# Two convolutional linear-attention blocks on 16 images of 128 channels

A Trainium2 kernel in raw Bass, and a series of changes to it. Each change is traced through the code, then its result is given.

The kernel runs two blocks over eight image pairs; each block projects to 384 q, k and v channels, convolves them (3x3 in block 0, 5x5 in block 1) and applies linear attention. A block's convolution is 24 sets of two 8-channel groups. For set `n`, GpSimd's `band` and ScalarE's `edges` fill one of four `tband` slots, TensorE multiplies `cin` by that band into a pair of PSUM banks, and VectorE's `conv_out` transposes the result into `cpos`. Block 0 gives each set its own bank pair with `conv`; block 1 puts two sets in one pair with `conv_two_sets`. The semaphores `s_tn`, `s_tb`, `s_grp` and `s_ce` count finished inner bands, complete bands, convolved sets and emptied sets, and order the four engines.

## The inputs

The reference program's inputs, by name, type and shape:

~~~text
x: float32 [16, 128, 16, 16]
L0_conv_g_norm: float32 [128]
L0_conv_q_w1: float32 [128, 128]
L0_conv_q_dw: float32 [128, 1, 3, 3]
L0_conv_k_w1: float32 [128, 128]
L0_conv_k_dw: float32 [128, 1, 3, 3]
L0_conv_v_w1: float32 [128, 128]
L0_conv_v_dw: float32 [128, 1, 3, 3]
L0_conv_out_w: float32 [128, 128]
L0_conv_g_out: float32 [128]
L1_conv_w_qkv: float32 [384, 128]
L1_conv_w_dw: float32 [384, 1, 5, 5]
L1_conv_w_pw: float32 [384, 8, 1, 1]
L1_conv_w_proj: float32 [128, 256]
L1_conv_bn_gamma: float32 [128]
L1_conv_bn_beta: float32 [128]
L1_conv_bn_mean: float32 [128]
L1_conv_bn_var: float32 [128]
~~~

## The kernel

This version passes the check below. Parts that the changes do not touch are left out, as marked.

~~~python
from contextlib import ExitStack
import concourse.bass as bass
from concourse import mybir
F32 = mybir.dt.float32
F32R = mybir.dt.float32r
I32 = mybir.dt.int32
ALU = mybir.AluOpType
ACT = mybir.ActivationFunctionType
AX = mybir.AxisListType
P = 128
C = 128
B, HH, WW = 16, 16, 16
NPOS = HH * WW
PAIRS = B // 2
PC = 2 * NPOS
XL, XH = 4, 4
CG = 8
NG = 3 * C // CG
GT = C // CG
NQ = 4
QC = C // NQ
NS = NG // 2
TS = GT // 2
HC = C // 2
UC = NS * CG
US = 256
CHUNK = 8
NC = NS // CHUNK
XQ = 4
QN = B * HH // XQ
GR = (0, 0), (0, 1), (1, 0), (1, 1)
VARIANT = 1, 0, 0, 2
HD0 = 16
HD1 = 8
NH1 = C // HD1
K0, K1 = 3, 5
PITCH = 8
PAD = 16
FRONT1 = 11
X_BANKS = 0, 1, 3
SETS_AHEAD = 2
GN1 = ((0, 2, 8), (2, 5, 10), (5, 8, 13))
KV_AT = 320
TSLOTS = 4
EPS = 1e-5
ATT_EPS = 1e-15
RSQRT_MAGIC = 1595932665.0
N0, N1 = -0.703952253, 0.703952253 * 2.38924456
H0, H1, H2 = 0.375, -1.25, 1.875
def conv_blocks_kernel(nc, x, g_norm, q_w1, q_dw, k_w1, k_dw, v_w1, v_dw, out_w, g_out,
                       w_qkv, w_dw, w_pw, w_proj, bn_gamma, bn_beta, bn_mean, bn_var, out):
    ctx = ExitStack()
    with ctx:
        def sb(name, shape, dt=F32):
            return ctx.enter_context(nc.sbuf_tensor(name, shape, dt))
        def sem(name):
            return ctx.enter_context(nc.semaphore(name))
# ... lines 58 to 60 left out
        cpos0 = sb("cpos0", [P, PAIRS * XL * C])
        tband = sb("tband", [P, TSLOTS, K1 * 3 * QC])
        taps = sb("taps", [P, NS * K1 * PITCH])
        ring_v = sb("ring_v", [P, 2, 2, XL * NQ, QC + 1])
        ctxm = sb("ctxm", [P, 2, 2, C + NH1])
        n0, n1 = (2 * PAD + NG * ks * PITCH for ks in (K0, K1))
        zrow0 = cpos0[0:CG, 0:n0]
        zrow1 = xres[0:CG].rearrange("p i n -> p (i n)")[:, 0:n1]
        dwst1 = cpos0[0:CG, n0:n0 + NG * K1 * K1]
        dwst0 = cpos0[0:CG, n0 + NG * K1 * K1:n0 + NG * (K1 * K1 + K0 * K0)]
        rows0 = nc.dram_tensor("tap_rows0", (CG, n0), F32).ap()
        rows1 = nc.dram_tensor("tap_rows1", (CG, n1), F32).ap()
# ... lines 73 to 113 left out
        with nc.sbuf_tensor("cin", [P, NC, XH, XQ, CHUNK, QN], F32) as cin:
# ... lines 115 to 120 left out
        banks = ctx.enter_context(nc.psum_tensor("bank", [P, 8, 512], F32))
# ... lines 122 to 202 left out
        def tile(t, xl):
            return t[:, xl * P:(xl + 1) * P]
        def image(t, b):
            return t.rearrange("p (n y b) -> p n y b", b=2, y=HH)[:, :, :, b]
        def image3(t, b):
            return t.rearrange("p (l h y b) -> p l h y b", l=XL, h=XH, b=2)[:, :, :, :, b]
        def natural(t):
            return t.rearrange("p (y h l) -> p l h y", h=XH, l=XL)
        def over_quarters(t):
            return t.unsqueeze(1).broadcast_to([P, NQ, QC])
        def by_quarter(t):
            return t.rearrange("p (h e) -> p h e", h=NQ)
        def quad(n):
            return slice(QC * n, QC * (n + 1))
        def heads_q(n):
            return cpos[0][:, :, :, quad(n)].rearrange("p i x (h d) -> p (i x) h d", d=HD0)
        def over_heads(t, n):
            return t[:, n].unsqueeze(3).broadcast_to([P, PAIRS * XL, 2, HD0])
        def half(n):
            return slice(HC * n, HC * (n + 1))
        def kv_sums(n):
            t = bank[6][:, KV_AT:KV_AT + 2 * (QC + 1)] if n < PAIRS else bank[4][:, 0:2 * (QC + 1)]
            return t.rearrange("p (b c) -> p b c", b=2)
        def unit(n):
            return banks[:, 2 * n:2 * n + 2, :].rearrange("p b n -> p (b n)").rearrange("p (l z) -> p l z", l=XL)
        def blocks(t):
            return t.rearrange("p (x c) -> p x c", c=QC)
        def odd_quads(queue, g, r, to, q, done):
            frm = to - 1 if r == 0 else (to + 1) % XH
            queue.dma_start(cin[quad(2 * g + r), :, to, q], cin[quad(2 * g + 1 - r), :, frm, q]).then_inc(done, 16)
        def both_odd_quads(queue, g, r, c):
            to, frm = (cin[quad(2 * g + n), c, :, XQ - 1] for n in (r, 1 - r))
            queue.dma_start(to[:, 1:4:2], frm[:, 2::-2] if r else frm[:, 0:3:2]).then_inc(s_db[c], 16)
        @block.sync
        def _(sp):
            for n in range(4):
                sp.dma_start(xin[:, n * 1024:(n + 1) * 1024].rearrange("p (b n) -> p b n", b=4),
                             x[4 * n:4 * n + 4].rearrange("b c h w -> c b (h w)")).then_inc(s_x[n], 16)
# ... lines 241 to 244 left out
            def spread(rows, ks, done):
                size = NS * ks * PITCH
                for g in range(2):
                    for r in range(2):
                        for l in range(XL):
                            o = PAD + g * size + ks // 2 - 2 - l + 4 * (1 - r)
                            at = QC * (2 * g + r) + CG * l
                            sp.dma_start(taps[at:at + CG, 0:size], rows[:, o:o + size]).then_inc(done, 16)
            def odd_quads_of_block(b):
                for q in range(XQ - 1):
                    sp.wait_ge(s_cin, 2 * PAIRS * b + 4 * (q + 1))
                    for to in (1, 3):
# ... lines 257 to 279 left out
        def _(pool):
            g = nc.gpsimd
            links = [0]
            def link(ins):
                links[0] += 1
                ins.then_inc(s_pool, 1)
                pool.wait_ge(s_pool, links[0])
            g.memset(mean4[:, :], 1.0 / 4)
# ... lines 288 to 290 left out
            def block_diagonal(m, w):
                mw = m[:, :].rearrange("p (n w) -> p n w", w=w)
                link(g.affine_select(out=mw, in_=mw, compare_op=ALU.is_ge, fill=0.0, base=0,
                                     pattern=[[-w, P // w], [0, w]], channel_multiplier=1))
                return g.affine_select(out=mw, in_=mw, compare_op=ALU.is_ge, fill=0.0, base=w - 1,
                                       pattern=[[w, P // w], [0, w]], channel_multiplier=-1)
# ... lines 297 to 325 left out
            def band(n, ks, weight):
                if n >= TSLOTS:
                    pool.wait_ge(s_grp, n - TSLOTS + 1)
                src = taps[:, 0:NS * ks * PITCH].rearrange("p (s k n) -> p s k n", s=NS, k=ks)[:, n % NS]
                dst = tband[:, n % TSLOTS, 0:ks * 3 * QC].rearrange("p (k v z) -> p k v z", k=ks, v=3)[:, :, 0]
                g.tensor_tensor(out=dst.rearrange("p k (x o) -> p k x o", o=CG),
                                in0=src[:, :, 0:XL].unsqueeze(3).broadcast_to([P, ks, XL, CG]),
                                in1=weight.unsqueeze(1).unsqueeze(1).broadcast_to([P, ks, XL, CG]),
                                op=ALU.mult).then_inc(s_tn, 1)
            def band0(n):
                band(n, K0, mask_c[:, :])
            def band1(n):
                band(NS + n, K1, pw[:, n, :])
            def q_shift(n):
                pool.wait_ge(s_qm, n + 1)
                g.tensor_tensor(out=heads_q(n), in0=heads_q(n), in1=over_heads(qmax, n),
                                op=ALU.subtract).then_inc(s_qs, 1)
            def q_scale(n):
                pool.wait_ge(s_qr, n + 1)
                g.tensor_tensor(out=heads_q(n), in0=heads_q(n), in1=over_heads(qsum, n),
                                op=ALU.mult).then_inc(s_qn, 1)
# ... lines 347 to 356 left out
            def mask_v(i, ready, values=None):
                values = blocks(cpos[2][:, i].rearrange("p x c -> p (x c)")) if values is None else blocks(values)
                for b in range(2):
                    last = g.tensor_scalar(ring_v[:, i % 2, b, :, 0:QC], values, mask_b[:, b:b + 1], 1.0,
                                           ALU.mult, ALU.mult)
                last.then_inc(ready, 1)
            pool.wait_ge(s_ce, NS)
            for step in range(PAIRS + 4):
                if step < PAIRS:
# ... lines 366 to 370 left out
            for i in range(PAIRS):
                pool.wait_ge(s_vr, 2 * (i + 1))
                pool.wait_ge(s_cx, PAIRS) if i < 2 else pool.wait_ge(s_kv, i - 1)
                mask_v(i, s_v1, ring_b[:, i % 2, :])
                if i == 2:
# ... lines 376 to 379 left out
            for n in range(TSLOTS, NS):
                band1(n)
            pool.wait_ge(s_ce, 2 * NS)
            for i in range(1, PAIRS):
                pool.wait_ge(s_kv, PAIRS + i - 1)
                mask_v(i, s_v1)
        @block.scalar
        def _(act):
# ... lines 388 to 391 left out
            for t, w in enumerate((q_dw, k_dw, v_dw)):
                n = GT * K0 * K0
                act.dma_start(dwst0[:, t * n:(t + 1) * n].rearrange("c (g k) -> c g k", g=GT),
                              w.rearrange("(g c) a h w -> c g (a h w)", c=CG)).then_inc(s_dw, 16)
            act.dma_start(dwst1.rearrange("c (g k) -> c g k", g=NG),
                          w_dw.rearrange("(g c) a h w -> c g (a h w)", c=CG)).then_inc(s_dw, 16)
            act.dma_start(staging[:, 4 * C:7 * C].rearrange("p (t c) -> p t c", t=3),
                          w_qkv.rearrange("(t p) c -> p t c", t=3)).then_inc(s_w, 16)
# ... lines 400 to 408 left out
            a.mul(owt[:, :], bank[0][:, 3 * C:4 * C], 0.5).then_inc(s_wte, 1)
            def normed(n, src, dst):
                act.wait_ge(s_ln, n + 1)
                for xl in range(XL):
                    last = a.activation(tile(dst, xl), tile(src, xl), ACT.Identity,
                                        scale=ln_s[:, n % 2, xl:xl + 1], bias=ln_b[:, n % 2, xl:xl + 1])
                last.then_inc(s_nrm, 1)
            def xg(i):
                if i >= 2:
                    act.wait_ge(s_xgt, i - 1)
                for b in range(2 if i else 1):
                    n = 2 * i + b
                    last = a.activation(image3(ring_a[:, i % 2, :], b), natural(xin[:, n * NPOS:(n + 1) * NPOS]),
                                        ACT.Identity, scale=gn_s[:, n:n + 1], bias=gn_b[:, n:n + 1])
                last.then_inc(s_xg, 1)
            def front_normed(i):
                if i >= 2:
                    act.wait_ge(s_nrm_t, i - 1)
                normed(i, bank[X_BANKS[i % 3]][:, :], ring_b[:, i % 2, :])
            def xn(i):
                act.wait_ge(s_nrm_t, i + 1)
                if i >= 2:
                    act.wait_ge(s_qkv, 2 * (i - 1))
                a.copy(ring_c[:, i % 2, :], bank[2][:, :]).then_inc(s_xn, 1)
# ... lines 433 to 443 left out
            def last_odd_quads(b):
                act.wait_ge(s_cin, 2 * PAIRS * (b + 1))
                for r in range(2):
                    both_odd_quads(act, 1, r, 0)
            def edges(n, ks):
                act.wait_ge(s_tn, n + 1)
                dst = tband[:, n % TSLOTS, 0:ks * 3 * QC].rearrange("p (k v z) -> p k v z", k=ks, v=3)
                for e in range(2):
                    last = a.activation(dst[:, :, 1 + e], dst[:, :, 0], ACT.Copy, scale=row_edge[:, e:e + 1])
                last.then_inc(s_tb, 1)
            act.wait_ge(s_mask, 1)
            for n in range(TSLOTS):
# ... lines 456 to 466 left out
            def residual(i):
                for b in range(2):
                    last = a.copy(image3(xres[:, i, :], b),
                                  natural(xin[:, (2 * i + b) * NPOS:(2 * i + b + 1) * NPOS]))
                last.then_inc(s_xp, 1)
# ... lines 472 to 490 left out
            def q_out(i):
                if i >= 2:
                    act.wait_ge(s_o, i - 1)
                a.copy(ring_b[:, i % 2, :], bank[1][:, :]).then_inc(s_qc, 1)
            def k_out(i):
                act.wait_ge(s_kt, i + 1)
                if i >= 2:
                    act.wait_ge(s_cx, i - 1)
                a.copy(ring_c[:, i % 2, :], bank[2][:, :]).then_inc(s_kp, 1)
            def tanh(i):
                act.wait_ge(s_o, i + 1)
                if i >= 2:
                    act.wait_ge(s_pr, i - 1)
                a.activation(ring_d[:, i % 2, :], bank[4][:, :], ACT.Tanh, scale=0.5).then_inc(s_th, 1)
            def z_normed(i):
                if i >= 2:
                    act.wait_ge(s_zt, i - 1)
                normed(PAIRS + i, bank[5 + i % 2][:, :], ring_e[:, i % 2, :])
            def xg1(i):
                act.wait_ge(s_gn, 3 + [i < i1 for i0, i1, _ in GN1].index(True))
                act.wait_ge(s_kt, PAIRS) if i < 2 else act.wait_ge(s_qkv, 2 * (PAIRS + i - 1))
                if i >= 2:
                    act.wait_ge(s_qp, i - 1)
# ... lines 514 to 518 left out
            def front1(i):
                act.wait_ge(s_cx, PAIRS) if i < 2 else act.wait_ge(s_kv, i - 1)
                act.wait_ge(s_o, PAIRS) if i < 2 else act.wait_ge(s_v1, i - 1)
                for n in range(2):
                    act.wait_ge(s_cin, 2 * (PAIRS + i) + n + 1)
                    at = slice(n * PC // 2, (n + 1) * PC // 2)
                    ps = unit(n)
                    a.activation(ring_c[:, i % 2, at].rearrange("p (l c) -> p l c", l=XL),
                                 ps[:, :, HC:2 * HC], ACT.Relu)
                    a.copy(ring_b[:, i % 2, at].rearrange("p (l c) -> p l c", l=XL),
                           ps[:, :, 2 * HC:3 * HC]).then_inc(s_vr, 1)
            def raw_q_out(i):
                act.wait_ge(s_qp, i + 1)
                act.wait_ge(s_pr, PAIRS) if i < 2 else act.wait_ge(s_num, i - 1)
                a.activation(ring_d[:, i % 2, :].rearrange("p (b n y) -> p b n y", b=2, y=HH),
                             bank[4][:, :].rearrange("p (n y b) -> p b n y", b=2, y=HH), ACT.Relu).then_inc(s_q1, 1)
            def q_out1(n):
                act.wait_ge(s_qt1, n + 1)
                act.wait_ge(s_num, PAIRS + n - 1)
                to = ring_d[:, n % 2, :].rearrange("p (b l h y) -> p b l h y", b=2, l=XL, h=XH)
                frm = bank[3][:, :].rearrange("p (l h y b) -> p b l h y", l=XL, h=XH, b=2)
                for b in range(2):
                    a.activation(to[:, b, :, 0:2], frm[:, b, :, 0:2], ACT.Relu)
                    last = a.activation(to[:, b, :, 2:4], frm[:, b, :, 3:1:-1], ACT.Relu)
                last.then_inc(s_qc1, 1)
            def half_out(i):
                act.wait_ge(s_ot, i + 1)
                a.copy(half0[:, i, :], bank[7][:, :]).then_inc(s_half, 1)
            for step in range(FRONT1 + PAIRS + 4):
                if 0 <= step - 3 < PAIRS:
                    tanh(step - 3)
                if 0 <= step - 1 < PAIRS:
                    q_out(step - 1)
                if 0 <= step - 5 < PAIRS:
                    z_normed(step - 5)
                if 0 <= step - 1 < PAIRS:
                    k_out(step - 1)
                if step < PAIRS:
                    k_exp(step)
                n = step - FRONT1
                if 0 <= n + 1 < PAIRS:
                    xg1(n + 1)
                if 0 <= n - 4 < PAIRS:
                    half_out(n - 4)
                if 0 <= n < PAIRS:
                    front1(n)
                    raw_q_out(n)
                if n == PAIRS - 1:
                    last_odd_quads(1)
                if 0 <= n - 4 < TSLOTS:
                    edges(NS + n - 4, K1)
            def k_relu(i):
                if i == 0:
                    act.wait_ge(s_ce, NS + 2 * TS)
                k = cpos[1][:, i].rearrange("p x c -> p (x c)")
                a.activation(k, k, ACT.Relu).then_inc(s_k1, 1)
            for n in range(TSLOTS, NS):
                edges(NS + n, K1)
                if n >= 2 * TS + TSLOTS:
                    k_relu(n - 2 * TS - TSLOTS)
            for i in range(PAIRS - TSLOTS, PAIRS):
                k_relu(i)
            for i in range(PAIRS):
                last = a.activation(xres[:, i, :], xres[:, i, :], ACT.Identity, bias=bn_bias[:, :])
            last.then_inc(s_xb, 1)
            def half1_out(i):
                act.wait_ge(s_ot, PAIRS + i + 1)
                if i >= 2:
                    act.wait_ge(s_fin, i - 1)
                a.copy(half1[:, i % 2, :], bank[7][:, :]).then_inc(s_half, 1)
            act.wait_ge(s_grp, 2 * NS)
            for step in range(PAIRS + 3):
                if 0 <= step - 2 < PAIRS:
# ... lines 592 to 595 left out
        def _(dve):
            v = nc.vector
            links = [0]
            def link(ins, meanwhile=None):
                links[0] += 1
                n = links[0]
                ins.then_inc(s_chain, 1)
                if meanwhile:
                    meanwhile.pop(0)()
                dve.wait_ge(s_chain, n)
            def rsqrt(dst, var, n, work=None):
                w, y, t = newt[:, 0, 0:n], newt[:, 1, 0:n], newt[:, 2, 0:n]
                link(v.tensor_scalar(w, var, EPS, None, ALU.add), work)
# ... lines 609 to 645 left out
            def fold_batchnorm():
                dve.wait_ge(s_w, 16 * 8)
                for t in range(3):
                    v.tensor_copy(pwrep[:, t], pwst[:, t, :].unsqueeze(1).broadcast_to([P, WW, CG]))
                rsqrt(bn_inv[:, :], vecs[:, 5:6], 1)
                link(v.tensor_tensor(bn_bias[:, :], bn_inv[:, :], vecs[:, 2:3], ALU.mult))
                v.tensor_scalar(wst[9].rearrange("p (g s e) -> p g s e", g=2, e=HD1),
                                wst[7].rearrange("p (s g e) -> p g s e", g=2, e=HD1), bn_bias[:, :], None, ALU.mult)
                v.tensor_scalar(wst[8], wst[8], bn_bias[:, :], None, ALU.mult).then_inc(s_bnw, 1)
                link(v.tensor_tensor(bn_inv[:, :], bn_bias[:, :], vecs[:, 4:5], ALU.mult))
                v.tensor_tensor(bn_bias[:, :], vecs[:, 3:4], bn_inv[:, :], ALU.subtract)
            def gn_aggregate(c, b0, n):
                for b in range(b0, b0 + n):
                    last = v.bn_aggr(gmv[:, b, :], gstats[:, b, :])
                last.then_inc(s_gnv, 1)
            def gn_variance(c, b0, n, ps):
                m, d = gtmp[:, 0, 0:n], gtmp[:, 1, 0:n]
                dve.wait_ge(s_gnp, 2 * c + 1)
                dve.wait_ge(s_gnv, 2 * c + 1)
                link(v.tensor_copy(m, ps[:, 0:n]))
                link(v.tensor_tensor(d, gmv[:, b0:b0 + n, 0], m, ALU.subtract))
                link(v.tensor_tensor(d, d, d, ALU.mult))
                v.tensor_tensor(gmv[:, b0:b0 + n, 1], gmv[:, b0:b0 + n, 1], d, ALU.add).then_inc(s_gnv, 1)
            def gn_scale(c, b0, n, ps, work=None):
                dve.wait_ge(s_gnp, 2 * c + 2)
                link(v.tensor_copy(gtmp[:, 2, 0:n], ps[:, B:B + n]))
                rsqrt(gn_s[:, b0:b0 + n], gtmp[:, 2, 0:n], n, work)
                v.scalar_tensor_tensor(out=gn_b[:, b0:b0 + n], in0=gtmp[:, 0, 0:n], scalar=-1.0,
                                       in1=gn_s[:, b0:b0 + n], op0=ALU.mult, op1=ALU.mult).then_inc(s_gn, 1)
            def tile_stats(n, src, xl):
                if xl == 0:
                    if n >= 1:
                        dve.wait_ge(s_lmv, n)
                    dve.wait_ge(s_xgt, n + 1) if n < PAIRS else dve.wait_ge(s_pr, n - PAIRS + 1)
                return v.bn_stats(lstats[:, xl, :], tile(src, xl))
            def moments(n, src, work, begun=0):
                for xl in range(begun, XL):
                    last = tile_stats(n, src, xl)
# ... lines 684 to 691 left out
            def conv_in(n, i, ps):
                o = i % 2 * QN // 2
                v.transpose(cin[:, :, 2 * n, i // 2, :, o:o + QN // 2],
                            ps[:, :, 0:UC].rearrange("p l (s c) -> p s l c", c=CG)).then_inc(s_cin, 1)
            def x_stats(b0, b1):
                for b in range(b0, b1):
                    if b % 4 == 0:
                        dve.wait_ge(s_x[b // 4], 16)
                    last = v.bn_stats(gstats[:, b, :], xin[:, b * NPOS:(b + 1) * NPOS])
                return last
# ... lines 702 to 712 left out
                    def convert(n, i=step - 3):
                        dve.wait_ge(s_qkv, 2 * i + n + 1)
                        conv_in(n, i, unit(2 + n))
# ... lines 716 to 720 left out
                if step == 0:
                    link(x_stats(B // 2, B))
                    gn_aggregate(1, B // 2, B // 2)
                if step == 1:
                    gn_variance(1, B // 2, B // 2, bank[7])
                if step == 2:
                    gn_scale(1, B // 2, B // 2, bank[7])
                    dve.wait_ge(s_ident, 1)
                    small_masks()
                    fold_batchnorm()
            def conv_out(n):
                dve.wait_ge(s_grp, n + 1)
                for q in range(2 if n < NS else 0):
                    g = 2 * (n % TS) + q
                    last = v.transpose(cpos[n % NS // TS][:, :, :, g * CG:(g + 1) * CG],
                                       bank[2 * (n % 4) + q][:, 0:B * HH])
                for q in range(2 if n >= NS else 0):
                    g = 2 * (n % TS) + q
                    for x in range(2):
                        last = v.transpose(cpos[n % NS // TS][half(x), :, :, g * CG:(g + 1) * CG],
                                           bank[2 * (n // 2 % 4) + q][half(n % 2), x * B * HH:(x + 1) * B * HH])
                last.then_inc(s_ce, 1)
            def q_max(n):
                dve.wait_ge(s_ce, 2 * n + 2)
                v.tensor_reduce(qmax[:, n], heads_q(n), op=ALU.max, axis=AX.X).then_inc(s_qm, 1)
            def q_sum(n):
                dve.wait_ge(s_qe, n + 1)
                link(v.tensor_reduce(qsum[:, n], heads_q(n), op=ALU.add, axis=AX.X))
                v.reciprocal(qsum[:, n], qsum[:, n]).then_inc(s_qr, 1)
            def k_max(i):
                dve.wait_ge(s_kq, i + 1)
                v.tensor_reduce(kneg[:, 2 * i:2 * i + 2],
                                bank[0][:, :].rearrange("p (n y b) -> p b n y", b=2, y=HH),
                                op=ALU.max, axis=AX.XY, negate=True).then_inc(s_kn, 1)
            dve.wait_ge(s_r0, 16)
            dve.wait_ge(s_r1, 16)
            for n in range(NS):
                conv_out(n)
                if n % 2 == 1 and n // 2 < NQ:
                    q_max(n // 2)
                m = n - 9
                if m >= 0 and m % 2 == 0 and m // 2 < NQ:
                    q_sum(m // 2)
            k_max(0)
# ... lines 765 to 776 left out
            def silu(i):
                dve.wait_ge(s_th, i + 1)
                v.scalar_tensor_tensor(out=ring_d[:, i % 2, :], in0=ring_d[:, i % 2, :], scalar=1.0,
                                       in1=bank[4][:, :], op0=ALU.add, op1=ALU.mult).then_inc(s_sl, 1)
            def x1(i):
                dve.wait_ge(s_zt, i + 1)
                dve.wait_ge(s_xp, i + 1)
                v.scalar_tensor_tensor(out=xres[:, i, :], in0=bank[7][:, :], scalar=vecs[:, 1:2],
                                       in1=xres[:, i, :], op0=ALU.mult, op1=ALU.add).then_inc(s_x1, 1)
            def x1_stats(i):
                dve.wait_ge(s_x1, i + 1)
                for b in range(2):
                    last = v.bn_stats(gstats[:, 2 * i + b, :], image(xres[:, i, :], b))
                for c, (i0, i1, _) in enumerate(GN1):
                    if i == i1 - 1:
                        link(last)
                        gn_aggregate(2 + c, 2 * i0, 2 * (i1 - i0))
            def kv_mask(n):
                dve.wait_ge(s_kv, n + 1)
                dve.wait_ge(s_o, PAIRS) if n < 2 else dve.wait_ge(s_num, n - 1)
                kv, size = kv_sums(n), [P, 2, NQ, QC]
                v.tensor_tensor(ctxm[:, n % 2, :, 0:C].rearrange("p b (h e) -> p b h e", h=NQ),
                                kv[:, :, 0:QC].unsqueeze(2).broadcast_to(size),
                                by_quarter(mask8[:, :]).unsqueeze(1).broadcast_to(size), ALU.mult)
                v.tensor_tensor(ctxm[:, n % 2, :, C:C + NH1],
                                mask8[:, :].rearrange("p (h d) -> p h d", d=HD1)[:, :, 0].unsqueeze(1).broadcast_to([P, 2, NH1]),
                                kv[:, :, QC:QC + 1].broadcast_to([P, 2, NH1]), ALU.mult).then_inc(s_kvm, 1)
            def attn_div(n):
                dve.wait_ge(s_num, n + 1)
                dve.wait_ge(s_zt, PAIRS) if n < 2 else dve.wait_ge(s_ot, n - 1)
                s = n % 2
                tiles = [bank[5 + b][:, 0:2 * (C + NH1)].rearrange("p (j c) -> p j c", j=2) for b in range(2)]
# ... lines 809 to 812 left out
                for b in range(2):
                    last = v.tensor_tensor(
                        ring_e[:, s, 2 * b * C:2 * (b + 1) * C].rearrange("p (j h d) -> p j h d", j=2, d=HD1),
                        tiles[b][:, :, 0:C].rearrange("p j (h d) -> p j h d", d=HD1),
                        den[:, s, b, :, :].unsqueeze(3).broadcast_to([P, 2, NH1, HD1]), ALU.mult)
                last.then_inc(s_div, 1)
            for step in range(FRONT1 + PAIRS + 1):
                work = []
# ... lines 821 to 862 left out
            for n in range(NS, 2 * NS):
                conv_out(n)
            dve.wait_ge(s_ce, 2 * NS)
            dve.wait_ge(s_kv, PAIRS - 1)
            for b in range(2):
# ... lines 868 to 870 left out
            def y(i):
                dve.wait_ge(s_fin, i + 1)
                if i >= 2:
                    dve.wait_ge(s_out[i % 2], 32 * (i // 2))
                for b in range(2):
                    v.tensor_tensor(natural(ring_b[:, i % 2, b * NPOS:(b + 1) * NPOS]),
                                    bank[2][:, b * NPOS:(b + 1) * NPOS].rearrange("p (l h y) -> p l h y", l=XL, h=XH),
                                    image3(xres[:, i, :], b), ALU.add).then_inc(s_y, 1)
# ... lines 879 to 887 left out
        def _(pe):
            t_ = nc.tensor
            def transposes(dst, src):
                for xl in range(XL):
                    last = t_.transpose(tile(dst, xl), src(xl), ident[:, :])
                return last
            def product(dst, stationary, moving, start=True, stop=True):
                return t_.matmul(dst, stationary, moving, start=start, stop=stop, skip_group_check=True)
            def gn_mean(c, k, b0, n, ps):
                pe.wait_ge(s_gnv, 2 * c + k + 1)
                product(ps[:, B * k:B * k + n], mean4[:, :], gmv[:, b0:b0 + n, k]).then_inc(s_gnp, 1)
            def units(n, rows, w, n0):
                for l in range(XL):
# ... lines 901 to 917 left out
            def back(i):
                pe.wait_ge(s_nrm, i + 1)
                if i >= 1:
                    pe.wait_ge(s_xn, i)
                transposes(bank[2], lambda xl: tile(ring_b[:, i % 2, :], xl)).then_inc(s_nrm_t, 1)
            def front_units(i):
                pe.wait_ge(s_xn, i + 1)
                for n in range(2):
                    if i >= 1:
                        pe.wait_ge(s_cin, 2 * (i - 1) + n + 1)
                    if i == 0 and n == 1:
                        pe.wait_ge(s_gn, 2)
                    units(n, ring_c[:, i % 2, :], w0t, 4).then_inc(s_qkv, 1)
            for step in range(PAIRS + 3):
# ... lines 932 to 941 left out
                if 0 <= step - 2 < PAIRS:
                    back(step - 2)
                if 0 <= step - 3 < PAIRS and step - 3 not in (0, PAIRS - 2):
                    front_units(step - 3)
                if step == 1:
# ... lines 947 to 952 left out
            pe.wait_ge(s_cin, 2 * PAIRS)
            for n in range(3):
                t_.transpose(tile(bank[4], n), wst[4 + n], ident[:, :])
            for n in range(3):
                product(tile(bank[5], n), pwrep[:, n].rearrange("p x c -> p (x c)"), ident[:, :])
            for n in range(2):
                last = t_.transpose(tile(bank[6], n), wst[9 - n], ident[:, :])
            last.then_inc(s_wt, 1)
            def conv(n, ks):
                s, band = n % NS, tband[:, n % TSLOTS, :]
                order = [ks // 2] + [k for k in range(ks) if k != ks // 2]
                pe.wait_ge(s_tb, n + 1)
                if s >= 4:
                    pe.wait_ge(s_ce, n - 3)
                if n == 0:
                    pe.wait_ge(s_da, (XQ - 1) * 16 * 8)
                if s % CHUNK == 0:
                    pe.wait_ge(s_db[s // CHUNK], (n // NS + 1) * 16 * 4)
                for k in order:
                    dy = k - ks // 2
                    lo, hi = max(0, -dy), min(HH, HH - dy)
                    for j in (0, 2, 1, 3):
                        o = (3 * k + VARIANT[j]) * QC
                        for g in range(2):
                            dst = bank[2 * (n % 4) + g][quad(j), 0:B * HH].rearrange("p (q i n) -> p q i n", q=XQ, i=2)
                            src = cin[half(g), s // CHUNK, j, :, s % CHUNK].rearrange("p q (i n) -> p q i n", i=2)
                            last = product(dst[:, :, :, 2 * lo:2 * hi], band[half(g), o:o + QC],
                                           src[:, :, :, 2 * (lo + dy):2 * (hi + dy)],
                                           start=k == order[0], stop=k == order[-1])
                last.then_inc(s_grp, 1)
            def conv_two_sets(m):
                order = [K1 // 2] + [k for k in range(K1) if k != K1 // 2]
                pe.wait_ge(s_tb, NS + 2 * m + 2)
                if m >= 4:
                    pe.wait_ge(s_ce, NS + 2 * (m - 3))
                if m == 0:
                    pe.wait_ge(s_da, 2 * (XQ - 1) * 16 * 8)
                c = 2 * m // CHUNK
                if 2 * m % CHUNK == 0:
                    pe.wait_ge(s_db[c], 2 * 16 * 4)
                for k in order:
                    dy = k - K1 // 2
                    lo, hi = max(0, -dy), min(HH, HH - dy)
                    for variant, x0, x1 in ((0, 1, 3), (1, 0, 1), (2, 3, 4)):
                        at = (3 * k + variant) * QC
                        for h in range(2):
                            s = 2 * m + h
                            for g in range(2):
                                o = B * HH * (variant == 2)
                                dst = bank[2 * (m % 4) + g][quad(2 * h + (variant == 0)), o:o + (x1 - x0) * B * HH]
                                src = cin[half(g), c, x0:x1, :, s % CHUNK].rearrange("p x q (i n) -> p (x q) i n", i=2)
                                last = product(dst.rearrange("p (x i n) -> p x i n", i=2, n=QN // 2)[:, :, :, 2 * lo:2 * hi],
                                               tband[half(g), s % TSLOTS, at:at + QC],
                                               src[:, :, :, 2 * (lo + dy):2 * (hi + dy)],
                                               start=k == order[0] and variant != 2, stop=k == order[-1])
                            if k == order[-1] and variant == 2:
                                last.then_inc(s_grp, 1)
            def kq_transpose(i):
                if i == 0:
                    pe.wait_ge(s_ce, NS - 3)
                    pe.wait_ge(s_qn, NQ)
                else:
                    pe.wait_ge(s_ke, i)
                    pe.wait_ge(s_qc, i)
                transposes(bank[0], lambda xl: cpos[1][:, i, xl])
                transposes(bank[1], lambda xl: cpos[0][:, i, xl]).then_inc(s_kq, 1)
            for n in range(NS):
                if n == 2:
                    pe.wait_ge(s_wte, 2)
                conv(n, K0)
            kq_transpose(0)
            def k_back(i):
                pe.wait_ge(s_ke, i + 1)
                if i == 0:
                    pe.wait_ge(s_ce, NS)
                if i >= 1:
                    pe.wait_ge(s_kp, i)
                transposes(bank[2], lambda xl: tile(ring_a[:, i % 2, :], xl)).then_inc(s_kt, 1)
# ... lines 1031 to 1040 left out
            def attend(i):
                pe.wait_ge(s_cm, i + 1)
                pe.wait_ge(s_qc, i + 1)
                if i >= 1:
                    pe.wait_ge(s_sl, i)
                for b in range(2):
                    last = product(image(bank[4][:, :], b), ctxm[:, i % 2, b, 0:C], image(ring_b[:, i % 2, :], b))
                last.then_inc(s_o, 1)
            def project(i):
                pe.wait_ge(s_sl, i + 1)
                if i >= 2:
                    pe.wait_ge(s_nrm, PAIRS + i - 1)
                for xl in range(XL):
                    last = product(tile(bank[5 + i % 2], xl), tile(ring_d[:, i % 2, :], xl), owt[:, :])
                last.then_inc(s_pr, 1)
            def z_transpose(i):
                pe.wait_ge(s_nrm, PAIRS + i + 1)
                if i >= 1:
                    pe.wait_ge(s_x1, i)
                transposes(bank[7], lambda xl: tile(ring_e[:, i % 2, :], xl)).then_inc(s_zt, 1)
# ... lines 1061 to 1064 left out
                    pe.wait_ge(s_qc, PAIRS)
                    pe.wait_ge(s_kp, PAIRS)
                    pe.wait_ge(s_cm, PAIRS)
                for n in range(2):
                    if i >= 1:
                        pe.wait_ge(s_vr, 2 * i - 1 + n)
                    units(n, ring_a[:, i % 2, :], w1t, 0).then_inc(s_qkv, 1)
            def raw_q(i):
                pe.wait_ge(s_q1, i) if i else pe.wait_ge(s_gn, 4)
                product(bank[4][:, :], w1q[:, :], ring_a[:, i % 2, :]).then_inc(s_qp, 1)
            def q_transpose1(i):
                if i == 0:
                    pe.wait_ge(s_ce, 2 * NS - 2)
                else:
                    pe.wait_ge(s_qc1, i)
                transposes(bank[3], lambda xl: cpos[0][:, i, xl]).then_inc(s_qt1, 1)
            def kv_product(n):
                if n < PAIRS:
                    pe.wait_ge(s_vr, 2 * (n + 1))
                else:
                    pe.wait_ge(s_k1, n - PAIRS + 1)
                if n == PAIRS:
                    pe.wait_ge(s_vfirst, 1)
                else:
                    pe.wait_ge(s_v1, n + 1 if n < PAIRS else n)
                if n == 0:
                    pe.wait_ge(s_nrm, 2 * PAIRS)
                else:
                    pe.wait_ge(s_kvm, n)
                if 1 <= n < PAIRS:
                    pe.wait_ge(s_div, n)
                if n == PAIRS:
                    pe.wait_ge(s_ce, 2 * NS)
                for x in range(2 * XL if n < PAIRS else XL):
                    for q in range(NQ):
                        if n < PAIRS:
                            rows, cols = half(q // 2), slice(x * HC + q % 2 * QC, x * HC + q % 2 * QC + QC)
                            k, values = ring_c[rows, n % 2, cols], ring_v[rows, n % 2, :, 2 * x + q % 2, :]
                        else:
                            k, values = cpos[1][:, n - PAIRS, x, quad(q)], ring_v[:, n % 2, :, x * NQ + q, :]
                        to = kv_sums(n).rearrange("p b c -> p (b c)")[quad(q)]
# ... lines 1106 to 1108 left out
            def attend1(n):
                pe.wait_ge(s_kvm, n + 1)
                pe.wait_ge(s_q1, n + 1) if n < PAIRS else pe.wait_ge(s_qc1, n - PAIRS + 1)
                if n == 0:
                    pe.wait_ge(s_nrm, 2 * PAIRS)
                else:
                    pe.wait_ge(s_div, n)
                for b in range(2):
                    for j in range(2):
                        last = product(bank[5 + b][:, j * (C + NH1):(j + 1) * (C + NH1)],
                                       tile(ring_d[:, n % 2, :], 2 * b + j), ctxm[:, n % 2, b, :])
                last.then_inc(s_num, 1)
            def o_transpose(n):
                pe.wait_ge(s_div, n + 1)
                if n == 0:
                    pe.wait_ge(s_gn, 5)
                else:
                    pe.wait_ge(s_half, n)
                transposes(bank[7], lambda xl: tile(ring_e[:, n % 2, :], xl)).then_inc(s_ot, 1)
            def gn_of_block1(c, k):
                i0, i1, _ = GN1[c]
                if k == 0:
                    pe.wait_ge((s_ke, s_sl, s_x1)[c], PAIRS)
                gn_mean(2 + c, k, 2 * i0, 2 * (i1 - i0), gn_sums[c])
            for step in range(FRONT1 + PAIRS + 2):
# ... lines 1134 to 1155 left out
                    qkv1(n)
                if step == GN1[2][2] + 1:
                    gn_of_block1(2, 1)
                if 0 <= n - 1 < PAIRS:
                    kv_product(n - 1)
                if 0 <= n < PAIRS:
                    raw_q(n)
                if step == GN1[2][2]:
                    gn_of_block1(2, 0)
                if PAIRS <= n < PAIRS + SETS_AHEAD:
                    if n == PAIRS:
                        pe.wait_ge(s_vr, 2 * PAIRS)
                    conv_two_sets(n - PAIRS)
                if n == 3:
                    attend1(n - 1)
                if 0 <= n - 3 < PAIRS:
                    o_transpose(n - 3)
                if 0 <= n - 1 < PAIRS and n != 3:
                    attend1(n - 1)
            o_transpose(PAIRS - 1)
            pe.wait_ge(s_half, PAIRS)
            for m in range(SETS_AHEAD, NS // 2):
                conv_two_sets(m)
            def final(i, half):
                if half == 1:
                    pe.wait_ge(s_half, PAIRS + i + 1)
                elif i >= 1:
                    pe.wait_ge(s_y, 2 * i)
                last = product(bank[2][:, :], wpt[:, half, :], half1[:, i % 2, :] if half else half0[:, i, :],
                               start=half == 0, stop=half == 1)
                if half == 1:
                    last.then_inc(s_fin, 1)
            for step in range(PAIRS + 3):
                if 0 <= step - 3 < PAIRS:
                    if step > 3:
                        final(step - 3, 0)
# ... lines 1192 to 1202 left out
_INS = ["x", "L0_conv_g_norm", "L0_conv_q_w1", "L0_conv_q_dw", "L0_conv_k_w1", "L0_conv_k_dw", "L0_conv_v_w1",
        "L0_conv_v_dw", "L0_conv_out_w", "L0_conv_g_out", "L1_conv_w_qkv", "L1_conv_w_dw", "L1_conv_w_pw",
        "L1_conv_w_proj", "L1_conv_bn_gamma", "L1_conv_bn_beta", "L1_conv_bn_mean", "L1_conv_bn_var"]
def kernel(**inputs):
# ... lines 1207 to 1212 left out
    for name in _INS:
        a = _np.ascontiguousarray(inputs[name])
        arrays[f"in_{name}_dram"] = a
        args.append(nc.dram_tensor(f"in_{name}_dram", a.shape, _mybir.dt.from_np(a.dtype), kind="ExternalInput").ap())
    shape = inputs["x"].shape
    args.append(nc.dram_tensor("out_dram", shape, _mybir.dt.float32, kind="ExternalOutput").ap())
# ... lines 1219 to 1222 left out
~~~

## The check

Each version is built for the chip and then run in the instruction-level simulator with its race detector on. The run must end, and the outputs must be finite and agree with the reference within bounds. A version can fail by a data race (a PSUM bank conflict among them), a semaphore race, a deadlock, NaN or inf, wrong values, a read of memory that it has not written, or a refusal by the build. The simulator fills memory that was never written with NaN and refuses most reads of bytes that still belong to an earlier tile.

## Change 1, to the kernel above

~~~diff
--- before.py
+++ after.py
@@ -535,12 +535,8 @@
             def q_out1(n):
                 act.wait_ge(s_qt1, n + 1)
                 act.wait_ge(s_num, PAIRS + n - 1)
-                to = ring_d[:, n % 2, :].rearrange("p (b l h y) -> p b l h y", b=2, l=XL, h=XH)
-                frm = bank[3][:, :].rearrange("p (l h y b) -> p b l h y", l=XL, h=XH, b=2)
-                for b in range(2):
-                    a.activation(to[:, b, :, 0:2], frm[:, b, :, 0:2], ACT.Relu)
-                    last = a.activation(to[:, b, :, 2:4], frm[:, b, :, 3:1:-1], ACT.Relu)
-                last.then_inc(s_qc1, 1)
+                a.activation(ring_d[:, n % 2, :].rearrange("p (b n y) -> p b n y", b=2, y=HH),
+                             bank[3][:, :].rearrange("p (n y b) -> p b n y", b=2, y=HH), ACT.Relu).then_inc(s_qc1, 1)
             def half_out(i):
                 act.wait_ge(s_ot, i + 1)
                 a.copy(half0[:, i, :], bank[7][:, :]).then_inc(s_half, 1)
@@ -730,15 +726,10 @@
                     fold_batchnorm()
             def conv_out(n):
                 dve.wait_ge(s_grp, n + 1)
-                for q in range(2 if n < NS else 0):
+                for q in range(2):
                     g = 2 * (n % TS) + q
                     last = v.transpose(cpos[n % NS // TS][:, :, :, g * CG:(g + 1) * CG],
                                        bank[2 * (n % 4) + q][:, 0:B * HH])
-                for q in range(2 if n >= NS else 0):
-                    g = 2 * (n % TS) + q
-                    for x in range(2):
-                        last = v.transpose(cpos[n % NS // TS][half(x), :, :, g * CG:(g + 1) * CG],
-                                           bank[2 * (n // 2 % 4) + q][half(n % 2), x * B * HH:(x + 1) * B * HH])
                 last.then_inc(s_ce, 1)
             def q_max(n):
                 dve.wait_ge(s_ce, 2 * n + 2)
@@ -966,6 +957,8 @@
                     pe.wait_ge(s_ce, n - 3)
                 if n == 0:
                     pe.wait_ge(s_da, (XQ - 1) * 16 * 8)
+                if n == NS:
+                    pe.wait_ge(s_da, 2 * (XQ - 1) * 16 * 8)
                 if s % CHUNK == 0:
                     pe.wait_ge(s_db[s // CHUNK], (n // NS + 1) * 16 * 4)
                 for k in order:
@@ -1004,9 +997,10 @@
                                 last = product(dst.rearrange("p (x i n) -> p x i n", i=2, n=QN // 2)[:, :, :, 2 * lo:2 * hi],
                                                tband[half(g), s % TSLOTS, at:at + QC],
                                                src[:, :, :, 2 * (lo + dy):2 * (hi + dy)],
-                                               start=k == order[0] and variant != 2, stop=k == order[-1])
+                                               start=k == order[0], stop=k == order[-1])
                             if k == order[-1] and variant == 2:
                                 last.then_inc(s_grp, 1)
+                print('PAIR',m,last.ins.name if hasattr(last,'ins') else dir(last))
             def kq_transpose(i):
                 if i == 0:
                     pe.wait_ge(s_ce, NS - 3)
@@ -1165,7 +1159,7 @@
                 if PAIRS <= n < PAIRS + SETS_AHEAD:
                     if n == PAIRS:
                         pe.wait_ge(s_vr, 2 * PAIRS)
-                    conv_two_sets(n - PAIRS)
+                    conv(NS + n - PAIRS, K1)
                 if n == 3:
                     attend1(n - 1)
                 if 0 <= n - 3 < PAIRS:
@@ -1174,8 +1168,8 @@
                     attend1(n - 1)
             o_transpose(PAIRS - 1)
             pe.wait_ge(s_half, PAIRS)
-            for m in range(SETS_AHEAD, NS // 2):
-                conv_two_sets(m)
+            for n in range(SETS_AHEAD, NS):
+                conv(NS + n, K1)
             def final(i, half):
                 if half == 1:
                     pe.wait_ge(s_half, PAIRS + i + 1)
~~~

The change computes all of block 1's convolution one set at a time with `conv`, and simplifies `conv_out` and `q_out1` to match. Two things are to be checked: whether the position order that `conv_out` leaves in `cpos` is the one `q_out1` now assumes, and whether `conv(NS + n, K1)` writes each bank pair only after its earlier contents have been read.

`conv` reads index `j` of `cin`'s `XH` axis and writes it to `[quad(j), 0:B * HH]`. `conv_out` transposes those 256 columns on all 128 partitions, and VectorE transposes 32x32 blocks, so index `j` stays on quadrant `j` of `cpos`. `q_transpose1` turns partitions into columns, so `bank[3]` holds "(l h y b)" with `h` as 0, 1, 2, 3. The new view in `q_out1` has `n` for `(l h)` and only moves `b` outward, so the orders agree. The k and v parts come through the same loop.

`conv(24)` and `conv(25)` take banks 0 to 3 after `pe.wait_ge(s_vr, 2 * PAIRS)`. That is the last `front1`, which itself waited for `s_cin` 32, so `conv_in` has read them too. `conv(26)` and `conv(27)` take banks 4 to 7. `attend1(7)` awaited `s_q1` 8 (bank 4) and `s_kvm` 8, `o_transpose(7)` awaited `s_div` 8 (banks 5, 6), and `s_half` 8 covers bank 7.

From set 28, `pe.wait_ge(s_ce, n - 3)` covers `conv_out(n - 4)`, the pair's previous reader. `q_transpose1(0)` awaits 46, which covers `conv_out(45)`, the last reader of bank 3.

Verdict: it passes the check.

Result: the version passed the check.

## Change 2, on top of change 1

This one passes the check and is taken as given; a later change starts from it.

~~~diff
--- before.py
+++ after.py
@@ -957,8 +957,6 @@
                     pe.wait_ge(s_ce, n - 3)
                 if n == 0:
                     pe.wait_ge(s_da, (XQ - 1) * 16 * 8)
-                if n == NS:
-                    pe.wait_ge(s_da, 2 * (XQ - 1) * 16 * 8)
                 if s % CHUNK == 0:
                     pe.wait_ge(s_db[s // CHUNK], (n // NS + 1) * 16 * 4)
                 for k in order:
@@ -973,34 +971,6 @@
                                            src[:, :, :, 2 * (lo + dy):2 * (hi + dy)],
                                            start=k == order[0], stop=k == order[-1])
                 last.then_inc(s_grp, 1)
-            def conv_two_sets(m):
-                order = [K1 // 2] + [k for k in range(K1) if k != K1 // 2]
-                pe.wait_ge(s_tb, NS + 2 * m + 2)
-                if m >= 4:
-                    pe.wait_ge(s_ce, NS + 2 * (m - 3))
-                if m == 0:
-                    pe.wait_ge(s_da, 2 * (XQ - 1) * 16 * 8)
-                c = 2 * m // CHUNK
-                if 2 * m % CHUNK == 0:
-                    pe.wait_ge(s_db[c], 2 * 16 * 4)
-                for k in order:
-                    dy = k - K1 // 2
-                    lo, hi = max(0, -dy), min(HH, HH - dy)
-                    for variant, x0, x1 in ((0, 1, 3), (1, 0, 1), (2, 3, 4)):
-                        at = (3 * k + variant) * QC
-                        for h in range(2):
-                            s = 2 * m + h
-                            for g in range(2):
-                                o = B * HH * (variant == 2)
-                                dst = bank[2 * (m % 4) + g][quad(2 * h + (variant == 0)), o:o + (x1 - x0) * B * HH]
-                                src = cin[half(g), c, x0:x1, :, s % CHUNK].rearrange("p x q (i n) -> p (x q) i n", i=2)
-                                last = product(dst.rearrange("p (x i n) -> p x i n", i=2, n=QN // 2)[:, :, :, 2 * lo:2 * hi],
-                                               tband[half(g), s % TSLOTS, at:at + QC],
-                                               src[:, :, :, 2 * (lo + dy):2 * (hi + dy)],
-                                               start=k == order[0], stop=k == order[-1])
-                            if k == order[-1] and variant == 2:
-                                last.then_inc(s_grp, 1)
-                print('PAIR',m,last.ins.name if hasattr(last,'ins') else dir(last))
             def kq_transpose(i):
                 if i == 0:
                     pe.wait_ge(s_ce, NS - 3)
~~~

## Change 3, to the kernel above

This one passes the check and is taken as given; a later change starts from it.

~~~diff
--- before.py
+++ after.py
@@ -39,6 +39,8 @@
 FRONT1 = 11
 X_BANKS = 0, 1, 3
 SETS_AHEAD = 2
+SINGLE_SETS = 2
+ROW_QUAD = 0, 1, 3, 2
 GN1 = ((0, 2, 8), (2, 5, 10), (5, 8, 13))
 KV_AT = 320
 TSLOTS = 4
@@ -225,6 +227,12 @@
             return t.rearrange("p (b c) -> p b c", b=2)
         def unit(n):
             return banks[:, 2 * n:2 * n + 2, :].rearrange("p b n -> p (b n)").rearrange("p (l z) -> p l z", l=XL)
+        def set_banks(n):
+            if n >= 2 * NS - SINGLE_SETS:
+                return 2 * ((NS // 2 + n - (2 * NS - SINGLE_SETS) - SINGLE_SETS // 2) % 4)
+            return 2 * (n % 4 if n < NS else n // 2 % 4)
+        def paired(n):
+            return NS <= n < 2 * NS - SINGLE_SETS
         def blocks(t):
             return t.rearrange("p (x c) -> p x c", c=QC)
         def odd_quads(queue, g, r, to, q, done):
@@ -567,13 +575,17 @@
                     last_odd_quads(1)
                 if 0 <= n - 4 < TSLOTS:
                     edges(NS + n - 4, K1)
+                if n == PAIRS + 1:
+                    for k in range(2):
+                        edges(NS + TSLOTS + k, K1)
             def k_relu(i):
                 if i == 0:
                     act.wait_ge(s_ce, NS + 2 * TS)
                 k = cpos[1][:, i].rearrange("p x c -> p (x c)")
                 a.activation(k, k, ACT.Relu).then_inc(s_k1, 1)
             for n in range(TSLOTS, NS):
-                edges(NS + n, K1)
+                if n >= TSLOTS + 2:
+                    edges(NS + n, K1)
                 if n >= 2 * TS + TSLOTS:
                     k_relu(n - 2 * TS - TSLOTS)
             for i in range(PAIRS - TSLOTS, PAIRS):
@@ -730,15 +742,15 @@
                     fold_batchnorm()
             def conv_out(n):
                 dve.wait_ge(s_grp, n + 1)
-                for q in range(2 if n < NS else 0):
+                for q in range(2):
                     g = 2 * (n % TS) + q
-                    last = v.transpose(cpos[n % NS // TS][:, :, :, g * CG:(g + 1) * CG],
-                                       bank[2 * (n % 4) + q][:, 0:B * HH])
-                for q in range(2 if n >= NS else 0):
-                    g = 2 * (n % TS) + q
-                    for x in range(2):
-                        last = v.transpose(cpos[n % NS // TS][half(x), :, :, g * CG:(g + 1) * CG],
-                                           bank[2 * (n // 2 % 4) + q][half(n % 2), x * B * HH:(x + 1) * B * HH])
+                    to, frm = cpos[n % NS // TS], bank[set_banks(n) + q]
+                    if paired(n):
+                        for x in range(2):
+                            last = v.transpose(to[half(x), :, :, g * CG:(g + 1) * CG],
+                                               frm[half(n % 2), x * B * HH:(x + 1) * B * HH])
+                    else:
+                        last = v.transpose(to[:, :, :, g * CG:(g + 1) * CG], frm[:, 0:B * HH])
                 last.then_inc(s_ce, 1)
             def q_max(n):
                 dve.wait_ge(s_ce, 2 * n + 2)
@@ -962,7 +974,9 @@
                 s, band = n % NS, tband[:, n % TSLOTS, :]
                 order = [ks // 2] + [k for k in range(ks) if k != ks // 2]
                 pe.wait_ge(s_tb, n + 1)
-                if s >= 4:
+                if n >= NS:
+                    pe.wait_ge(s_ce, 2 * NS - 8 + 2 * (n - (2 * NS - SINGLE_SETS)))
+                elif s >= 4:
                     pe.wait_ge(s_ce, n - 3)
                 if n == 0:
                     pe.wait_ge(s_da, (XQ - 1) * 16 * 8)
@@ -974,7 +988,8 @@
                     for j in (0, 2, 1, 3):
                         o = (3 * k + VARIANT[j]) * QC
                         for g in range(2):
-                            dst = bank[2 * (n % 4) + g][quad(j), 0:B * HH].rearrange("p (q i n) -> p q i n", q=XQ, i=2)
+                            at = quad(j if n < NS else ROW_QUAD[j])
+                            dst = bank[set_banks(n) + g][at, 0:B * HH].rearrange("p (q i n) -> p q i n", q=XQ, i=2)
                             src = cin[half(g), s // CHUNK, j, :, s % CHUNK].rearrange("p q (i n) -> p q i n", i=2)
                             last = product(dst[:, :, :, 2 * lo:2 * hi], band[half(g), o:o + QC],
                                            src[:, :, :, 2 * (lo + dy):2 * (hi + dy)],
@@ -999,7 +1014,7 @@
                             s = 2 * m + h
                             for g in range(2):
                                 o = B * HH * (variant == 2)
-                                dst = bank[2 * (m % 4) + g][quad(2 * h + (variant == 0)), o:o + (x1 - x0) * B * HH]
+                                dst = bank[set_banks(NS + 2 * m) + g][quad(2 * h + (variant == 0)), o:o + (x1 - x0) * B * HH]
                                 src = cin[half(g), c, x0:x1, :, s % CHUNK].rearrange("p x q (i n) -> p (x q) i n", i=2)
                                 last = product(dst.rearrange("p (x i n) -> p x i n", i=2, n=QN // 2)[:, :, :, 2 * lo:2 * hi],
                                                tband[half(g), s % TSLOTS, at:at + QC],
@@ -1074,7 +1089,7 @@
                 product(bank[4][:, :], w1q[:, :], ring_a[:, i % 2, :]).then_inc(s_qp, 1)
             def q_transpose1(i):
                 if i == 0:
-                    pe.wait_ge(s_ce, 2 * NS - 2)
+                    pe.wait_ge(s_ce, 2 * NS - 4)
                 else:
                     pe.wait_ge(s_qc1, i)
                 transposes(bank[3], lambda xl: cpos[0][:, i, xl]).then_inc(s_qt1, 1)
@@ -1173,9 +1188,14 @@
                 if 0 <= n - 1 < PAIRS and n != 3:
                     attend1(n - 1)
             o_transpose(PAIRS - 1)
-            pe.wait_ge(s_half, PAIRS)
-            for m in range(SETS_AHEAD, NS // 2):
+            pe.wait_ge(s_div, PAIRS)
+            pe.wait_ge(s_q1, PAIRS)
+            for m in range(SETS_AHEAD, (NS - SINGLE_SETS) // 2):
+                if m == 3:
+                    pe.wait_ge(s_half, PAIRS)
                 conv_two_sets(m)
+            for n in range(2 * NS - SINGLE_SETS, 2 * NS):
+                conv(n, K1)
             def final(i, half):
                 if half == 1:
                     pe.wait_ge(s_half, PAIRS + i + 1)
~~~

## Change 4, to the kernel above

~~~diff
--- before.py
+++ after.py
@@ -1174,8 +1174,8 @@
                     attend1(n - 1)
             o_transpose(PAIRS - 1)
             pe.wait_ge(s_half, PAIRS)
-            for m in range(SETS_AHEAD, NS // 2):
-                conv_two_sets(m)
+            for n in range(SETS_AHEAD, NS):
+                conv(NS + n, K1)
             def final(i, half):
                 if half == 1:
                     pe.wait_ge(s_half, PAIRS + i + 1)
~~~

The change replaces the `conv_two_sets` calls that follow the `s_half` wait with single-set `conv(NS + n, K1)` calls, starting at `SETS_AHEAD`. Two things are to be checked: whether each block-1 set raises `s_grp` exactly once, in the order `conv_out` and `band` count, and whether `conv` leaves its results in the banks, quads and columns that `conv_out` reads for `n >= NS`.

In the step loop, `conv_two_sets(0)` and `conv_two_sets(1)` already compute sets 24 to 27, since each call does two sets, and raise `s_grp` to 28. The new loop starts at `SETS_AHEAD` = 2, so its first call is `conv(26)`: sets 26 and 27 are computed and counted twice.

`band(30)` reuses slot 30 % 4 = 2 once `s_grp` reaches 27, which the first computation of set 26 has already given. GpSimd then replaces the band in that slot, and `edges(30)` writes its two edge variants. `conv(26)` reads slot 26 % 4 = 2, beginning with `j` = 0, the edge variant 1. It awaits only `s_tb` 27, long passed. The preceding `s_half` 8 orders TensorE after `half_out(7)`, which ScalarE issues before the later `edges` loop containing `edges(30)`. So that read of `tband` is unordered with ScalarE's write: a data race.

The second place is faulty too. `conv(28)` fills columns 0 to 255 of banks 0 and 1, while `conv_out(28)` reads 512 columns of banks 4 and 5. `conv(26)` is issued first.

Verdict: it fails with a data race.

Result: the version failed with a data race.

~~~text
RaceCondition: Single-core race (core 0)
READ(tband) without proper synchronization with prior op WRITE(tband) which is Activation instruction #301, but this READ is only synchronized with Activation instructions through #296.
Prior Instruction I-1350 : ACT Activation wait:S[inner_band_ready]>=31 out=[dt.float32@tband_set+992:[[1920, 128], [96, 5], [1, 32]]] in=[dt.float32@tband_set+960:[[1920, 128], [96, 5], [1, 32]], 0, dt.float32@row_edge_set:[[2, 128], [1, 1]], 0] func=ActivationFunctionType.Copy 
Current Instruction I-4920 :  PE Matmult wait:S[band_ready]>=27 out=[dt.float32@bank_set+2048:[[4096, 32], [1, 256]]] in=[dt.float32@cin_set+128:[[24576, 64], [512, 4], [1, 64]], dt.float32@tband_set+1184:[[1920, 64], [1, 32]]] start_tensor_calc=True stop_tensor_calc=False tile_size=(64, 32) tile_position=(0, 0) 
~~~

## Change 5, on top of change 3

~~~diff
--- before.py
+++ after.py
@@ -584,8 +584,7 @@
                 k = cpos[1][:, i].rearrange("p x c -> p (x c)")
                 a.activation(k, k, ACT.Relu).then_inc(s_k1, 1)
             for n in range(TSLOTS, NS):
-                if n >= TSLOTS + 2:
-                    edges(NS + n, K1)
+                edges(NS + n, K1)
                 if n >= 2 * TS + TSLOTS:
                     k_relu(n - 2 * TS - TSLOTS)
             for i in range(PAIRS - TSLOTS, PAIRS):
~~~

The change removes the condition in the later ScalarE loop, so `edges(NS + n, K1)` runs there for every `n` from `TSLOTS`. Two things are to be checked: whether each value of `s_tb` that `conv_two_sets` and `conv` await implies that their own bands are complete, and whether every `edges` call finds its own set's band in its `tband` slot, with no matmul reading that slot.

The step loop runs `edges` for sets 24 to 29, which brings `s_tb` to 30. The later loop now begins with `edges(28)` and `edges(29)` again, which raise it to 32 before `edges(30)` has run. `conv_two_sets(3)` awaits 24 + 6 + 2 = 32 for sets 30 and 31, so its wait no longer implies their edge variants. That is one fault.

The repeated `edges(28)` breaks earlier. It awaits `s_tn` 29, already reached, and rewrites variants 1 and 2 in slot 28 % 4 = 0. `conv_two_sets(2)` reads slot 0 for set 28. It awaits `s_tb` 30, `s_div` 8 and `s_q1` 8, all of which can hold before the repeat.

ScalarE's last order with TensorE is `half_out(7)`, which awaits `s_ot` 8 from `o_transpose(7)`. TensorE issues `conv_two_sets(2)` after that transpose, so no wait puts its reads before the rewrite. ScalarE therefore writes `tband` slot 0 while matmuls of set 28 may be reading variant 1 there: a data race, met at the first repeated call.

Verdict: it fails with a data race.

Result: the version failed with a data race.

~~~text
RaceCondition: Single-core race (core 0)
WRITE(tband) without proper synchronization with prior op READ(tband) which is PE instruction #1931, but this WRITE is only synchronized with PE instructions through #1926.
Prior Instruction I-4927 :  PE Matmult out=[dt.float32@bank_set+2048:[[4096, 32], [1, 256]]] in=[dt.float32@cin_set+256:[[24576, 64], [512, 4], [1, 64]], dt.float32@tband_set+224:[[1920, 64], [1, 32]]] start_tensor_calc=True stop_tensor_calc=False tile_size=(64, 32) tile_position=(0, 0) 
Current Instruction I-1350 : ACT Activation wait:S[inner_band_ready]>=29 out=[dt.float32@tband_set+32:[[1920, 128], [96, 5], [1, 32]]] in=[dt.float32@tband_set:[[1920, 128], [96, 5], [1, 32]], 0, dt.float32@row_edge_set:[[2, 128], [1, 1]], 0] func=ActivationFunctionType.Copy 
~~~

## Change 6, on top of change 2

~~~diff
--- before.py
+++ after.py
@@ -957,6 +957,8 @@
                     pe.wait_ge(s_ce, n - 3)
                 if n == 0:
                     pe.wait_ge(s_da, (XQ - 1) * 16 * 8)
+                if n == NS:
+                    pe.wait_ge(s_da, 2 * (XQ - 1) * 16 * 8)
                 if s % CHUNK == 0:
                     pe.wait_ge(s_db[s // CHUNK], (n // NS + 1) * 16 * 4)
                 for k in order:
@@ -1038,7 +1040,7 @@
                 product(bank[4][:, :], w1q[:, :], ring_a[:, i % 2, :]).then_inc(s_qp, 1)
             def q_transpose1(i):
                 if i == 0:
-                    pe.wait_ge(s_ce, 2 * NS - 2)
+                    pe.wait_ge(s_ce, 2 * NS - 4)
                 else:
                     pe.wait_ge(s_qc1, i)
                 transposes(bank[3], lambda xl: cpos[0][:, i, xl]).then_inc(s_qt1, 1)
~~~

The change restores the `s_da` wait in `conv` at `n == NS` and lowers the `s_ce` count awaited by `q_transpose1(0)` from `2 * NS - 2` to `2 * NS - 4`. Two things are to be checked: whether `s_da` can reach the awaited count before `conv(NS, K1)`, and whether `conv_out` has finished reading `bank[3]` when `q_transpose1(0)` writes it.

`conv(0)` awaits `s_da` 3 * 16 * 8 = 384 for block 0, and the restored line awaits 768 for both blocks; the kernel at the top awaits the same 768 before the same set in `conv_two_sets(0)`. The printed wait in `odd_quads_of_block` asks for `s_cin` 28 at most in block 1. Before `conv(24)` TensorE has awaited `s_vr` 16, which stands behind `s_cin` 32. The count can be reached.

In this version every block-1 set goes through `conv` into banks `2 * (n % 4) + g`. Bank 3 serves the sets with `n % 4` = 1, the last being 45. `conv_out(n)` raises `s_ce` to `n + 1`, so 44 means that `conv_out(43)` is done. `conv_out(44)` and `conv_out(45)` may still be outstanding, and the second transpose of `conv_out(45)` reads `bank[3]` on all 128 partitions.

TensorE's last wait inside the convolutions, `conv(47)`, is also for 44. After its own wait for `2 * NS - 4` = 44, `q_transpose1(0)` writes `bank[3]` on all quadrants while VectorE may be reading it. The Trainium skill's page "PSUM — Partial Sum Buffer" calls two engines on one bank and quadrant a collision.

Verdict: it fails with a data race.

Result: the version failed with a data race.

~~~text
PsumBankConflict: PSUM bank conflict (core 0): PE WRITE(bank) and the earlier DVE READ(bank) both use PSUM bank 3, partitions 0-31, and nothing orders them: the earlier instruction is DVE instruction #570 and engine PE is only synchronized with DVE instructions through #566. Two engines may not access one 2048-byte PSUM bank within the same 32-partition quadrant at the same time, reads included and whether or not their bytes overlap (here partitions 0-127 on DVE and 0-127 on PE): the bank is one single-ported RAM per partition and the hardware does not arbitrate. On trn2 the NEFF runs to completion and NRT reports TRAINIUM_NC_ERROR_TYPE_PSUM_COLLISION (NRT_EXEC_COMPLETED_WITH_ERR, code 1004), a colliding read can return corrupted data and a colliding Activation or DVE write is mostly dropped; measured for every pairing of a PE write, an Activation read or write and a DVE read or write in one block, clean across quadrants and across banks. Order the two with a semaphore wait, or put them on different banks. (neuron-cc's scheduler fences such pairs, in a pass concourse does not run; Tile serializes the accesses to each PSUM bank.)
[cut]
~~~
